# A change to a kernel

A Trainium2 kernel in raw Bass. Each change is traced through the code before it is run; then its result is given, and at the end why.

## The inputs

From the reference program:

~~~python
kernel_name = 'mk_early_fusion_d1_tok_img768_r4_5f6175'
~~~

The reference program's inputs, by name, type and shape:

~~~text
x: float32 [16, 224, 224, 3]
txt: float32 [16, 128, 192]
L0_tok_W: float32 [3840, 192]
L0_tok_b: float32 [192]
L0_attn_in_proj_w: float32 [16, 768, 192]
L0_attn_conv_w: float32 [16, 384, 1, 4]
L0_attn_conv_b: float32 [16, 384]
L0_attn_x_proj_w: float32 [16, 80, 384]
L0_attn_dt_proj_w: float32 [16, 384, 48]
L0_attn_dt_proj_b: float32 [16, 384]
L0_attn_A_log: float32 [16, 384, 16]
L0_attn_D: float32 [16, 384]
L0_attn_out_proj_w: float32 [16, 192, 384]
L0_attn_norm_w: float32 [16, 192]
L0_attn_final_norm_w: float32 [192]
L0_ffn_gate_weight: float32 [16, 192]
L0_ffn_Wg: float32 [16, 768, 192]
L0_ffn_Wu: float32 [16, 768, 192]
L0_ffn_Wd: float32 [16, 192, 768]
L0_ffn_Ws_g: float32 [384, 192]
L0_ffn_Ws_u: float32 [384, 192]
L0_ffn_Ws_d: float32 [192, 384]
~~~

## The kernel

This version passes the check below. Parts that the changes do not touch are left out, as marked.

~~~python
from contextlib import ExitStack
import numpy as np
import concourse.bass as bass
from concourse import mybir
ALU = mybir.AluOpType
ACT = mybir.ActivationFunctionType
F32 = mybir.dt.float32
BF16 = mybir.dt.bfloat16
F16 = mybir.dt.float16
I32 = mybir.dt.int32
U32 = mybir.dt.uint32
B = 16
# ... lines 13 to 17 left out
L = PATCHES + TXT
T = B * L
H = 192
HC = H // 2
I, N, R, KC, NL = 384, 16, 48, 4, 16
IT = I // 128
XROWS = 112
RB = R + 1
NQ = 4
# ... lines 27 to 33 stand in the diff
CAP = -(-T // E_N * 2)
FE, FS = 768, 384
EF, SF = FE // 128, FS // 128
CH = 8
CW = T // CH
TS = 108
TPL = L // TS
TPC = CW // TS
SL = CAP // TS
assert CAP == CW == TPC * TS and L == TPL * TS and CAP == SL * TS and CAP == 2 * L
BIAS = 32
def wait(eng, s, value):
    if not isinstance(value, int) or value > 0:
        eng.wait_ge(s, value)
# ... lines 48 to 53 left out
def reached(eng, s, count):
    if not isinstance(count, int) or count > 0:
        eng.wait_ge(s, count + BIAS)
def raise_counts(eng, *sems):
    for s in sems:
        eng.sem_inc(s, BIAS)
def embed(nc, cst, x_T, ins, raw_tables):
    patches, tok_w, tok_b, text, sel_raw, A_all = (
# ... lines 62 to 87 left out
    with ExitStack() as ctx:
        def sb(name, shape, dt=F32):
            return ctx.enter_context(nc.sbuf_tensor(name, shape, dt))
        def sem(name):
            return ctx.enter_context(nc.semaphore(name))
        w = sb("tok_w5", [HC, 5, 8, H])
# ... lines 94 to 100 stand in the diff
        s_x = [sem("s_x0"), sem("s_x1")]
        s_v = sem("s_v")
        s_mm = sem("s_mm")
        s_ev = sem("s_ev")
        s_cst = sem("s_cst")
        s_tab = sem("s_tab")
        with nc.Block() as block:
            @block.sync
            def _(sp):
                sp.dma_start(w[:, :, :, :].rearrange("p k c d -> p (k c d)"), tok_w).then_inc(s_w, 16)
                sp.dma_start(bias[:, :], tok_b).then_inc(s_w, 16)
                for i, (r, c, at, n, image) in enumerate(chunks):
                    wait(sp, s_mm, 2 * (i - 1))
# ... lines 114 to 140 left out
            def _(pe):
                pe.wait_ge(s_v, 20)
                for i, (r, c, at, n, image) in enumerate(chunks):
                    pe.wait_ge(s_x[i % 2], 16 * (i // 2 + 1))
                    for half in range(2):
                        wait(pe, s_ev, 2 * i + half - 3)
                        for kc in range(8):
# ... lines 148 to 150 left out
                            mm = pe.matmul(acc[:, 2 * (i % 2) + half, 0:n],
                                           wv[:, kc, edge_h + 2 * edge_w, half * HC:(half + 1) * HC],
                                           x_in[i % 2][:, kc, 0:n], start=(kc == 0), stop=(kc == 7))
                        mm.then_inc(s_mm, 1)
# ... lines 155 to 165 stand in the diff
                act.wait_ge(s_w, 32)
                for i, (r, c, at, n, image) in enumerate(chunks):
                    for half in range(2):
                        act.wait_ge(s_mm, 2 * i + half + 1)
                        out, shape = place(half, r, c, image)
                        src = acc[:, 2 * (i % 2) + half, 0:n]
                        if "r" in shape:
                            src = src.rearrange("p (b r c) -> p b r c", **shape)
                        elif "b" in shape:
                            src = src.rearrange("p (b c) -> p b c", **shape)
                        act.activation(out, src, ACT.Identity, bias=bias[:, half:half + 1]).then_inc(s_ev, 1)
def first_norm(nc, cst, x_T, h_rows):
    with ExitStack() as ctx:
        sq = ctx.enter_context(nc.sbuf_tensor("ln_sq", [HC, 2, L], F32))
        rs = ctx.enter_context(nc.sbuf_tensor("ln_rs", [HC, L], F32))
        ps = ctx.enter_context(nc.psum_tensor("ln_ps", [HC, 2, BANK], F32))
# ... lines 182 to 184 left out
        s_sq = ctx.enter_context(nc.semaphore("s_ln_squares"))
# ... lines 186 to 188 left out
        ones96 = cst["ones96"]
        with nc.Block() as block:
# ... lines 191 to 202 left out
            def _(pe):
                def step(b, centre=True, scale=True):
                    if centre:
                        after(pe, s_cen, 2 * b + 2)
                        for half in range(2):
                            mm = pe.matmul(ps[:, 0, 0:L], ones96[:, :], x_T[:, half, tokens(b + 1)],
                                           start=(half == 0), stop=(half == 1))
                        mm.then_inc(s_mean, 1)
                    if scale:
                        pe.wait_ge(s_sq, b + 1)
                        after(pe, s_rs, 2 * b)
                        for half in range(2):
                            mm = pe.matmul(ps[:, 1, 0:L], ones96[:, :], sq[:, half, :], start=(half == 0), stop=(half == 1))
# ... lines 216 to 219 left out
            def _(dve):
                def step(b, centre=True, scale=True):
# ... lines 222 to 227 left out
                    if scale:
                        after(dve, s_rs, 2 * b + 2)
                        for half in range(2):
                            dve.tensor_tensor(x_T[:, half, tokens(b)], x_T[:, half, tokens(b)], rs[:, :],
                                              ALU.mult).then_inc(s_out, 1)
# ... lines 233 to 236 left out
            def _(act):
                start_counts(act, s_rs)
                with act.Fori(0, B) as b:
# ... lines 240 to 242 left out
                    act.activation(sq[:, :, :], x_T[:, :, c], ACT.Square).then_inc(s_sq, 1)
                    after(act, s_var, b + 1)
                    after(act, s_out, 2 * b)
                    act.activation(rs[:, :], ps[:, 1, 0:L], ACT.Ln, bias=cst["eps"][0:HC, 0:1], scale=1.0 / H).then_inc(s_rs, 1)
                    after(act, s_rs, 2 * b + 1)
# ... lines 248 to 256 stand in the diff
        def sem(name):
            return ctx.enter_context(nc.semaphore(name))
        w_u = sb("w_u", [HC, 2, I])
# ... lines 260 to 265 left out
        A_cur = sb("A_cur", [128, IT * N])
        cb_cur = sb("cb_cur", [128, IT])
        nw_cur = sb("nw_cur", [HC, 2])
        A_all, cb_all, nw_all = params
# ... lines 270 to 272 left out
        u_raw = sb("u_raw", [128, IT, KC - 1 + L])
        u_pre = sb("u_pre", [128, IT, L])
        u_act = [sb(f"u_act{i}", [128, IT, L]) for i in range(2)]
# ... lines 276 to 294 stand in the diff
        y_ps = ps[:, 4:6, 0:YW]
        c_ps = ps[:, 6, 0:L]
        pj = ps[:, 7, 0:L]
        s_free = sem("s_free")
        s_exp = sem("s_exp")
        s_dbu = sem("s_dbu")
        s_scan = sem("s_scan")
        s_cbc = sem("s_cbc")
        s_prod = sem("s_prod")
        s_sum = sem("s_sum")
        s_skip = sem("s_skip")
        s_gate = sem("s_gate")
        s_out = sem("s_out")
        s_oev = sem("s_oev")
        s_sq = sem("s_sq")
        s_ss = sem("s_ss")
        s_lnss = sem("s_lnss")
        s_rstd = sem("s_rstd")
# ... lines 313 to 318 left out
        s_ua = sem("s_ua")
        s_xp = sem("s_xp")
        s_xpev = sem("s_xpev")
        s_dtp = sem("s_dtp")
        s_dtev = sem("s_dtev")
# ... lines 324 to 333 stand in the diff
        s_pA = sem("s_pA")
        s_pB = sem("s_pB")
# ... lines 336 to 341 stand in the diff
                                              sem("s_wd"))
        def cols(unit):
            if isinstance(unit, int):
                return slice(unit % B * L, unit % B * L + L)
            return bass.ds(unit % B * L, L)
        def layer(unit):
            return (unit if not isinstance(unit, int) else max(unit, 0)) // B
# ... lines 349 to 367 stand in the diff
            it, half, lo, hi = SKIPS[i]
            if i == 0:
                reached(pe, s_ua, u + 1)
                wait(pe, s_wd, 16 * (layer(u) + 1))
            at = half * YW + lo - it * L
            mm = pe.matmul(y_ps[:, half, lo:hi], w_d[:, it, :], u_act[par][:, it, at:at + hi - lo],
                           start=False, stop=False)
            if i == len(SKIPS) - 1:
                mm.then_inc(s_skip, 1)
        def te_z(pe, p, par, it):
            if it == 0:
                wait(pe, s_wz, 16 * (layer(p) + 1))
# ... lines 380 to 382 left out
            for c in range(2):
                mm = pe.matmul(pj, w_z[:, c, it * 128:it * 128 + 128], x_norm[par][:, c, :],
                               start=(c == 0), stop=(c == 1))
            mm.then_inc(s_z, 1)
        def te_out(pe, u, half, lone=False):
# ... lines 388 to 397 left out
            for it in range(IT):
                mm = pe.matmul(pj[0:HC, :], w_o[:, it, half * HC:(half + 1) * HC], y_gated[:, it, :],
                               start=False, stop=(it == IT - 1))
            mm.then_inc(s_out, 1)
        def te_u(pe, k, par, it, scan, b1):
# ... lines 403 to 413 left out
            for c in range(2):
                mm = pe.matmul(pj, w_u[:, c, it * 128:it * 128 + 128], x_norm[par][:, c, :],
                               start=(c == 0), stop=(c == 1))
            mm.then_inc(s_u, 1)
        def te_conv(pe, k, it):
# ... lines 419 to 423 left out
            for tap in range(KC):
                mm = pe.matmul(pj, w_cv[:, it * KC + tap, :], u_raw[:, it, tap:tap + L],
                               start=(tap == 0), stop=(tap == KC - 1))
            mm.then_inc(s_cv, 1)
        def te_ss(pe, j, b1):
# ... lines 429 to 433 left out
            for c in range(2):
                mm = pe.matmul(pj[0:HC, :], ones96[:, :], sq[:, c, :], start=(c == 0), stop=(c == 1))
            mm.then_inc(s_ss, 1)
        def te_xp(pe, k, par):
            reached(pe, s_cvev, 3 * k + 3)
            reached(pe, s_ua, k + 1)
            wait(pe, s_wx, 32 * (layer(k) + 1))
            for it in range(IT):
                mm = pe.matmul(pj[0:XROWS, :], w_x[:, it, :], u_act[par][:, it, :], start=(it == 0), stop=(it == IT - 1))
            mm.then_inc(s_xp, 1)
        def te_dt(pe, k, it):
            if it == 0:
                reached(pe, s_xpev, k + 1)
            else:
                reached(pe, s_dtev, 3 * k + it)
            pe.matmul(pj, w_dt[:, it * 128:it * 128 + 128], xp_rows[0:RB, :], start=True, stop=True).then_inc(s_dtp, 1)
# ... lines 450 to 468 stand in the diff
                    te_u(pe, k, par, n - 6, scan, b1)
                if n in (9, 10, 11) and a1:
                    te_conv(pe, k, n - 9)
                if n == 12 and a1:
# ... lines 473 to 486 stand in the diff
            act.copy(A_cur[:, :], pick(A_all, IT * N, u)).then_inc(s_pA, 1)
        def se_copy_cb(act, k):
            reached(act, s_cvev, 3 * k)
            act.copy(cb_cur[:, :], pick(cb_all, IT, k)).then_inc(s_pB, 1)
        def se_copy_nw(act, j):
            reached(act, s_xw, j)
            act.copy(nw_cur[:, :], pick(nw_all, 2, j)).then_inc(s_pN, 1)
        def se_z(act, p, it):
# ... lines 495 to 497 left out
            act.copy(z_pre[:, it, :], pj).then_inc(s_zev, 1)
        def se_out(act, u, half):
            reached(act, s_out, 2 * u + half + 1)
            act.sem_inc(s_held, 1)
# ... lines 502 to 522 left out
        def se_sq(act, j):
            reached(act, s_ss, j)
            act.sem_inc(s_held, 1)
            act.activation(sq[:, :, :], x_T[:, :, cols(j)], ACT.Square).then_inc(s_sq, 1)
        def se_log_ss(act, j):
            reached(act, s_ss, j + 1)
            reached(act, s_xn, j)
            act.activation(rstd[:, :], pj[0:HC, :], ACT.Ln, bias=cst["eps"][0:HC, 0:1], scale=1.0 / H).then_inc(s_lnss, 1)
        def se_rstd(act, j):
            reached(act, s_lnss, j + 1)
            act.activation(rstd[:, :], rstd[:, :], ACT.Exp, scale=-0.5).then_inc(s_rstd, 1)
        def se_weighted_x(act, j, par):
            reached(act, s_pN, j + 1)
            reached(act, s_z, 3 * (j - 1))
            act.sem_inc(s_held, 1)
            for c in range(2):
                ins = act.activation(x_norm[par][:, c, :], x_T[:, c, cols(j)], ACT.Copy, scale=nw_cur[:, c:c + 1])
# ... lines 540 to 573 stand in the diff
            if scan:
# ... lines 575 to 581 stand in the diff
                    se_softplus(act, p, 0)
                if n == 2:
                    act.preload_act_table_set(LOG_SET)
                    if b1:
                        se_softplus(act, p, 1)
                    se_log_ss(act, j)
                    act.preload_act_table_set(MAIN_SET)
                if n == 3:
                    se_rstd(act, j)
# ... lines 591 to 601 stand in the diff
                    se_weighted_x(act, j, other)
                if n in (6, 7) and scan:
                    se_out(act, u, n - 6)
                if n in (8, 9, 10) and a1:
# ... lines 606 to 608 left out
                if n in (11, 12, 13) and a1:
                    se_conv(act, k, n - 11)
                if n == 13 and a1:
                    se_silu(act, k, par, b1)
                if n == 14 and a1:
# ... lines 614 to 651 stand in the diff
            other = 1 - par
            for n in range(N):
# ... lines 654 to 675 stand in the diff
            pool.tensor_tensor(x_norm[par][:, :, :], x_norm[par][:, :, :],
                               rstd[:, :].unsqueeze(1).broadcast_to([HC, 2, L]), ALU.mult).then_inc(s_xn, 1)
# ... lines 678 to 703 stand in the diff
        def sp_store_b(sp, k, par):
            reached(sp, s_xpev, k + 1)
# ... lines 706 to 725 stand in the diff
            sp.dma_start(w_u[:, :, :].rearrange("p a b -> p (a b)"), at(weights["u"], HC, la)).then_inc(s_wu, 16)
        def load_wc(sp, la):
            sp.dma_start(w_cv[:, :, :].rearrange("p a b -> p (a b)"), at(weights["cv"], 128, la)).then_inc(s_wc, 16)
        def load_wd(sp, la):
            sp.dma_start(w_d[:, :, :].rearrange("p a b -> p (a b)"), at(weights["d"], 128, la)).then_inc(s_wd, 16)
        def load_wx(sp, la):
            sp.dma_start(w_x[:, :, :].rearrange("p a b -> p (a b)"), at(weights["x"], 128, la)).then_inc(s_wx, 16)
            sp.dma_start(w_dt[:, :], at(weights["dt"], RB, la)).then_inc(s_wx, 16)
        def load_wz(sp, la):
            sp.dma_start(w_z[:, :, :].rearrange("p a b -> p (a b)"), at(weights["z"], HC, la)).then_inc(s_wz, 16)
        def load_wo(sp, la):
            sp.dma_start(w_o[:, :, :].rearrange("p a b -> p (a b)"), at(weights["o"], 128, la)).then_inc(s_wo, 16)
# ... lines 738 to 746 left out
        with nc.Block() as block:
            @block.sync
            def _(sp):
# ... lines 750 to 756 left out
                with sp.Fori(0, NL) as la:
# ... lines 758 to 776 left out
                    def reload_z(q):
                        if q == 0:
                            reached(sp, s_z, 3 * (first + B))
                            sp.sem_inc(s_go, 1)
                            load_wz(sp, (la + 1) % NL)
                    def reload_d(q):
                        if q == 1:
                            reached(sp, s_skip, first + B)
                            sp.sem_inc(s_go, 1)
                            load_wd(sp, (la + 1) % NL)
                    sync_step(sp, first, 0, reload=reload_o)
# ... lines 788 to 790 left out
                            sync_step(sp, first + 2 * pair + par, par)
                    sync_step(sp, first + B - 4, 0)
                    sync_step(sp, first + B - 3, 1, reload=reload_u)
# ... lines 794 to 801 stand in the diff
                sp.wait_ge(s_wz, 16 * (NL + 1))
                sp.wait_ge(s_wd, 16 * (NL + 1))
                sp.wait_ge(s_wo, 16 * (NL + 1))
            @block.tensor
            def _(pe):
# ... lines 807 to 813 stand in the diff
                te_out(pe, UNITS, 0, lone=True)
                te_out(pe, UNITS, 1, lone=True)
# ... lines 816 to 822 stand in the diff
                all_units(scalar_step, act)
                se_dt(act, UNITS + 1, 1)
                se_dt(act, UNITS + 1, 2)
                se_out(act, UNITS, 0)
# ... lines 827 to 839 stand in the diff
                all_units(vector_step, dve)
                ve_product(dve, UNITS, -1)
                ve_gate(dve, UNITS, (UNITS - 1) % 2)
# ... lines 843 to 850 stand in the diff
                pool.memset(u_raw[:, :, 0:KC - 1], 0.0).then_inc(s_free, 1)
                pool.wait_ge(s_free, FREED)
                all_units(gpsimd_step, pool)
def shared_expert(nc, cst, x_T, h_rows, ins, n_rows, score_rows, out):
    ident, ones96 = cst["ident"], cst["ones96"]
    with ExitStack() as ctx:
        def sb(name, shape, dt=F32):
            return ctx.enter_context(nc.sbuf_tensor(name, shape, dt))
        def sem(name):
            return ctx.enter_context(nc.semaphore(name))
# ... lines 861 to 877 left out
        ps = ctx.enter_context(nc.psum_tensor("f_ps", [128, 8, BANK], F32))
# ... lines 879 to 883 left out
        s_sum = sem("f_sum")
        s_ln = sem("f_ln")
        s_sq = sem("f_sqd")
# ... lines 887 to 899 left out
        s_go = sem("f_go")
# ... lines 901 to 909 left out
        with nc.Block() as block:
# ... lines 911 to 943 left out
            def _(pe):
                def total(src, ready, count):
                    after(pe, ready, count)
                    for c in range(2):
                        mm = pe.matmul(p_sum, ones96[:, :], src[:, c, :], start=(c == 0), stop=(c == 1))
                    mm.then_inc(s_sum, 1)
                def gate_up(b, i, it):
                    after(pe, s_act, 6 * b + 2 * it)
                    j = (i + it) % 2
                    for w, p in ((w_g, p_g[j]), (w_u, p_u[j])):
                        for c in range(2):
                            mm = pe.matmul(p, w[:, c, it * 128:(it + 1) * 128], nrm[i][:, c, :],
# ... lines 956 to 1089 left out
def choose_tokens(nc, cst, ins, score_rows, index, weight):
    ident = cst["ident"]
    with ExitStack() as ctx:
        def sb(name, shape, dt=F32):
            return ctx.enter_context(nc.sbuf_tensor(name, shape, dt))
        def sem(name):
            return ctx.enter_context(nc.semaphore(name))
        same = sb("c_same", [128, 128])
        before = sb("c_before", [128, 128])
# ... lines 1099 to 1122 left out
        ps = ctx.enter_context(nc.psum_tensor("c_ps", [128, 8, BANK], F32))
# ... lines 1124 to 1130 left out
        s_sp = sem("c_split")
# ... lines 1132 to 1261 left out
def experts(nc, cst, ins, n_rows, index, weight, out):
    ident = cst["ident"]
    with ExitStack() as ctx:
        def sb(name, shape, dt=F32):
            return ctx.enter_context(nc.sbuf_tensor(name, shape, dt))
        def sem(name):
            return ctx.enter_context(nc.semaphore(name))
# ... lines 1269 to 1273 left out
        rows = [sb(f"e_rows{i}", [TS, SL, H]) for i in range(2)]
# ... lines 1275 to 1279 left out
        ps = ctx.enter_context(nc.psum_tensor("e_ps", [128, 8, BANK], F32))
# ... lines 1281 to 1293 left out
        s_go = sem("e_go")
# ... lines 1295 to 1299 left out
        with nc.Block() as block:
# ... lines 1301 to 1347 left out
            def _(pe):
                def turn(e, i, pair):
                    pe.wait_ge(s_row[i], 16 * SL * (pair + 1))
                    for t in range(SL):
                        after(pe, s_x, SL * e + t)
                        for c in range(2):
                            mm = pe.transpose(ps[0:HC, t % 2, c * TS:(c + 1) * TS], rows[i][:, t, c * HC:(c + 1) * HC],
                                              ident[0:TS, 0:TS])
                        mm.then_inc(s_tr, 1)
                def body(e, i, pair):
# ... lines 1358 to 1360 left out
                    for r in range(GU):
                        f, half = r // 2, r % 2
                        after(pe, s_act, GU * e + r)
                        for w, bank in ((w_g, 2), (w_u, 4)):
                            for c in range(2):
                                mm = pe.matmul(ps[:, bank + half, 0:L], w[i][:, c, f * 128:(f + 1) * 128],
# ... lines 1367 to 1369 left out
                    for t in range(SL):
                        after(pe, s_y, SL * e + t - 1 + SL)
                        for f in range(EF):
                            mm = pe.matmul(ps[0:TS, 6 + t % 2, 0:H], av[:, f, t * TS:(t + 1) * TS], w_d[i][:, f, :],
# ... lines 1374 to 1400 left out
            def _(dve):
                def body(e, i, pair):
                    for r in range(GU):
# ... lines 1404 to 1411 left out
                        dve.tensor_tensor(av[:, f, half * L:(half + 1) * L], gg[r % 2][:, :], ps[:, 4 + half, 0:L],
                                          ALU.mult).then_inc(s_act, 1)
                    dve.wait_ge(s_ix, 2 * e + 2)
                    after(dve, s_old, e)
                    for t in range(SL):
                        after(dve, s_dn, SL * e + t + 1 + SL)
                        dve.tensor_scalar(y[i][:, t, :], ps[0:TS, 6 + t % 2, 0:H], wt[i][:, t:t + 1], 0.5,
                                          ALU.mult, ALU.mult).then_inc(s_y, 1)
                start_counts(dve, s_act, s_gg, s_y)
                dve.sem_inc(s_act, 1)
                dve.sem_inc(s_gg, 1)
                dve.sem_inc(s_y, SL)
                pairs(dve, body)
# ... lines 1425 to 1430 stand in the diff
        def sb(name, shape, dt=F32):
# ... lines 1432 to 1438 stand in the diff
            x_T = stream.enter_context(nc.sbuf_tensor("x_T", [HC, 2, T], F32))
            with ExitStack() as scoped:
                tables = {name: scoped.enter_context(nc.sbuf_tensor("tab" + name, [rows, NL * width], F32))
                          for name, rows, width in (("A", 128, IT * N), ("cb", 128, IT), ("nw", HC, 2))}
# ... lines 1443 to 1449 stand in the diff
        choose_tokens(nc, cst, ins, score_rows, index, weight)
        experts(nc, cst, ins, n_rows, index, weight, out)
def halves(w):
    *lead, _, n = w.shape
    return np.moveaxis(w.reshape(*lead, 2, HC, n), -3, -2).reshape(*lead, HC, 2 * n)
def lay_out(a):
    x = a["x"].reshape(B, G, 2, HP, G, 2, HP, C_IN).transpose(2, 5, 3, 6, 7, 0, 1, 4)
# ... lines 1457 to 1461 left out
    patches = np.concatenate([p.reshape(HC, 8, -1) for p in parts], axis=2)
    tok_w = a["L0_tok_W"].reshape(2, HP, 2, HP, 5, C_IN, H).transpose(4, 0, 2, 1, 3, 5, 6)
    tok_w = tok_w.reshape(5, 8, HC, H).transpose(2, 0, 1, 3).reshape(HC, 5 * 8 * H)
    text = a["txt"].transpose(2, 0, 1).reshape(2, HC, B, TXT)
# ... lines 1466 to 1472 stand in the diff
        rows = np.arange(128)
        tiles[:, rows, :, :, rows] = w.reshape(NL, IT, 128, k).transpose(2, 0, 1, 3)
        return tiles
    in_T = a["L0_attn_in_proj_w"].transpose(0, 2, 1)
    xp = a["L0_attn_x_proj_w"]
    xp_pad = np.zeros((NL, XROWS, I), xp.dtype)
    xp_pad[:, 0:R], xp_pad[:, 64:64 + N], xp_pad[:, 96:96 + N] = xp[:, 0:R], xp[:, R + N:], xp[:, R:R + N]
    def k_tiles(w):
# ... lines 1481 to 1489 stand in the diff
    number = np.stack([token // 64, token % 64], axis=3).astype(f32).reshape(TS, TPC * 128 * 2)
    comb = np.array([[64, 0], [1, 0], [0, 1], [0, 1], [0, 1]], f32)
    return {
        "patches": patches, "tok_w": tok_w, "tok_b": a["L0_tok_b"].reshape(2, HC).T, "text": text,
        "tab_A": tab_A, "tab_cb": channels(a["L0_attn_conv_b"][:, :, None]),
        "tab_nw": a["L0_attn_norm_w"].reshape(NL, 2, HC).transpose(2, 0, 1).reshape(HC, NL * 2),
# ... lines 1496 to 1499 left out
        "w_dt": np.concatenate([a["L0_attn_dt_proj_w"].transpose(0, 2, 1), a["L0_attn_dt_proj_b"][:, None, :]],
                               axis=1).reshape(NL * RB, I),
        "w_o": k_tiles(a["L0_attn_out_proj_w"].transpose(0, 2, 1)).reshape(NL * 128, IT * H),
        "fw": a["L0_attn_final_norm_w"].reshape(2, HC).T,
        "w_gate": halves(a["L0_ffn_gate_weight"].T),
        "ws_g": halves(a["L0_ffn_Ws_g"].T), "ws_u": halves(a["L0_ffn_Ws_u"].T), "ws_d": k_tiles(a["L0_ffn_Ws_d"].T),
# ... lines 1506 to 1512 stand in the diff
    }
def kernel(**inputs):
    import concourse.bacc as bacc
    from concourse.bass_utils import run_bass_kernel_spmd
    nc = bacc.Bacc("TRN2", target_bir_lowering=False, num_devices=1)
    arrays = {k: np.ascontiguousarray(v) for k, v in lay_out({k: np.asarray(v) for k, v in inputs.items()}).items()}
    ins = {k: nc.dram_tensor("in_" + k, v.shape, mybir.dt.from_np(v.dtype), kind="ExternalInput").ap()
# ... lines 1520 to 1524 left out
~~~

## The check

Each version is built for the chip and then run in the instruction-level simulator with its race detector on. The run must end, and the outputs must be finite and agree with the reference within bounds. A version can fail by a data race, a semaphore race, a deadlock, NaN or inf, wrong values, a read of memory that it has not written, or a refusal by the build. The simulator fills memory that was never written with NaN and refuses most reads of bytes that still belong to an earlier tile.

## Change 1, to the kernel above

~~~diff
--- before.py
+++ after.py
@@ -27,7 +27,9 @@
 UNITS = B * NL
 BANK = 512
 YW = IT * L // 2
-RING = 4
+NR = 4
+RING = 8
+DRING = 4
 EPS = 1e-5
 HALF_ULP = 2.0 ** -24
 E_N = 16
@@ -94,7 +96,6 @@
         wv = sb("tok_wv", [HC, 8, 4, H])
         bias = sb("tok_bias", [HC, 2])
         x_in = [sb(f"patch_in{i}", [HC, 8, NX]) for i in range(2)]
-        sel_f = sb("sel_f", [80, N * 128])
         acc = ctx.enter_context(nc.psum_tensor("tok_acc", [HC, 4, BANK], F32))
         s_w = sem("s_tokw")
         s_txt = sem("s_txt")
@@ -155,11 +156,11 @@
             @block.scalar
             def _(act):
                 act.dma_start(cst["ident"][:, :], ins["ident"]).then_inc(s_cst, 16)
-                act.dma_start(sel_f[:, :], sel_raw).then_inc(s_cst, 16)
+                act.dma_start(cst["sel_c"][64:80, :, :].rearrange("p q m -> p (q m)"), sel_raw).then_inc(s_cst, 16)
+                act.dma_start(cst["fold"][:, :], ins["fold"]).then_inc(s_cst, 16)
                 for name in ("A", "cb", "nw"):
                     act.dma_start(raw_tables[name][:, :], ins["tab_" + name]).then_inc(s_cst, 16)
-                act.wait_ge(s_cst, 80)
-                act.copy(cst["sel_c"][:, :, :].rearrange("p n m -> p (n m)"), sel_f[:, :])
+                act.wait_ge(s_cst, 96)
                 act.activation(A_all[:, :], A_all[:, :], ACT.Exp).then_inc(s_tab, 1)
                 act.wait_ge(s_tab, 1)
                 act.mul(A_all[:, :], A_all[:, :], -1.0)
@@ -248,9 +249,9 @@
                     act.activation(rs[:, :], rs[:, :], ACT.Exp, scale=-0.5).then_inc(s_rs, 1)
 MAIN_SET = "exp_and_others"
 LOG_SET = "natural_log"
-FREED = 2 + RING + 2 + 1 + 1 + RING + 2 + 1 + 1
-def run_layers(nc, cst, x_T, params, weights, b_rows):
-    ident, ones96, sel_c = cst["ident"], cst["ones96"], cst["sel_c"]
+FREED = 2 + RING + 1 + 1 + 2 + 1 + 1
+def run_layers(nc, cst, x_T, params, weights, b_rows, dt_rows, dtu_rows):
+    ident, ones96, sel_c, fold = cst["ident"], cst["ones96"], cst["sel_c"], cst["fold"]
     with ExitStack() as ctx:
         def sb(name, shape, dt=F32):
             return ctx.enter_context(nc.sbuf_tensor(name, shape, dt))
@@ -276,19 +277,17 @@
         z_pre = sb("z_pre", [128, IT, L])
         z_act = [sb(f"z_act{i}", [128, IT, L]) for i in range(2)]
         xp_rows = sb("xp_rows", [XROWS, L])
-        dt_pos = sb("dt_pos", [128, IT, L])
         exp_x = sb("exp_x", [128, IT, L])
-        log_w = sb("log_w", [128, IT, L])
         one_e = sb("one_e", [128, IT, L])
-        c_rest = sb("c_rest", [48, L])
-        c_split = [sb(f"c_split{i}", [80, L], BF16) for i in range(2)]
-        dt = [sb(f"dt{i}", [128, IT, L]) for i in range(2)]
-        dtu = [sb(f"dtu{i}", [128, IT, L]) for i in range(2)]
+        c_rows = [sb(f"c_rows{i}", [80, L]) for i in range(2)]
+        dt = sb("dt", [128, IT, L])
+        dtu = sb("dtu", [128, IT, L])
+        dt_rep = sb("dt_rep", [128, NR, IT, L])
+        dtu_rep = sb("dtu_rep", [128, NR, IT, L])
         y_gated = sb("y_gated", [128, IT, L])
-        b_bc = sb("b_bc", [128, N, L])
-        dbu = [sb(f"dbu{i}", [128, IT, L]) for i in range(RING)]
+        b_rep = sb("b_rep", [128, NQ, L])
+        dbu = [sb(f"dbu{i}", [128, IT, L]) for i in range(DRING)]
         h = [sb(f"h{i}", [128, IT, L]) for i in range(RING)]
-        hc = [sb(f"hc{i}", [128, IT, L]) for i in range(RING)]
         ps = ctx.enter_context(nc.psum_tensor("ps", [128, 8, BANK], F32))
         ps_flat = ps[:, :, :].rearrange("p b c -> p (b c)")
         decay = [ps_flat[:, 0:IT * L], ps_flat[:, 2 * BANK:2 * BANK + IT * L]]
@@ -324,10 +323,7 @@
         s_sp = sem("s_sp")
         s_d1 = sem("s_d1")
         s_dt = sem("s_dt")
-        s_chi = sem("s_chi")
-        s_cr = sem("s_cr")
-        s_cmid = sem("s_cmid")
-        s_clo = sem("s_clo")
+        s_cq = sem("s_cq")
         s_z = sem("s_z")
         s_zev = sem("s_zev")
         s_za = sem("s_za")
@@ -336,6 +332,9 @@
         s_pN = sem("s_pN")
         s_bst = sem("s_bst")
         s_bq = [sem(f"s_bq{q}") for q in range(NQ)]
+        s_dst = [sem("s_dst_dt"), sem("s_dst_dtu")]
+        s_dtr = [sem(f"s_dtr{r}") for r in range(NR)]
+        s_dur = [sem(f"s_dur{r}") for r in range(NR)]
         s_held = sem("s_held")
         s_go = sem("s_go")
         s_wu, s_wx, s_wz, s_wo, s_wc, s_wd = (sem("s_wu"), sem("s_wx"), sem("s_wz"), sem("s_wo"), sem("s_wc"),
@@ -349,19 +348,20 @@
         def pick(table, width, unit):
             la = layer(unit) % NL
             return table[:, la * width:(la + 1) * width] if isinstance(la, int) else table[:, bass.ds(la * width, width)]
-        def te_bcast(pe, u, par, n):
-            if n == 0:
-                reached(pe, s_clo, u + 1)
-            reached(pe, s_prod, 16 * u + n + 1)
-            pe.matmul(c_ps, sel_c[:, n, :], c_split[par][:, :], start=True, stop=True).then_inc(s_cbc, 1)
-        def te_sum(pe, u, n):
-            reached(pe, s_prod, 16 * u + n + 2)
-            if n == 0:
+        def te_bcast(pe, u, par, q):
+            if q == 0:
+                reached(pe, s_cq, u + 1)
+            reached(pe, s_prod, 16 * u + 4 * q + 1)
+            pe.matmul(c_ps, sel_c[64:80, q, :], c_rows[par][64:80, :], start=True, stop=True).then_inc(s_cbc, 1)
+        def te_sum(pe, u, q):
+            reached(pe, s_prod, 16 * u + 4 * q + 5)
+            if q == 0:
                 reached(pe, s_gate, u + 1)
-            src = hc[n % RING][:, :, :].rearrange("p i t -> p (i t)")
             for half in range(2):
-                mm = pe.matmul(y_ps[:, half, :], ident[:, :], src[:, half * YW:(half + 1) * YW],
-                               start=(n == 0), stop=(n % N == N - 1))
+                for r in range(NR):
+                    src = h[(4 * q + r) % RING][:, :, :].rearrange("p i t -> p (i t)")
+                    mm = pe.matmul(y_ps[32 * r:32 * r + 32, half, :], fold[:, :], src[:, half * YW:(half + 1) * YW],
+                                   start=(q == 0), stop=(q % NQ == NQ - 1))
             mm.then_inc(s_sum, 1)
         SKIPS = ((0, 0, 0, L), (1, 0, L, YW), (1, 1, 0, 2 * L - YW), (2, 1, 2 * L - YW, YW))
         def te_skip(pe, u, par, i):
@@ -450,19 +450,19 @@
         def tensor_step(pe, u, par, scan=True, a1=True, b1=True):
             p, k, j = u + 1, u + 2, u + 3
             for n in range(N):
-                if scan:
-                    te_bcast(pe, u, par, n)
-                    if n != 1:
-                        te_sum(pe, u, n - 1)
+                if scan and n % 4 == 1:
+                    te_bcast(pe, u, par, n // 4)
+                if scan and n == 1:
+                    te_sum(pe, u, -1)
+                if scan and n in (6, 10, 14):
+                    te_sum(pe, u, n // 4 - 1)
                 if n == 0:
                     te_ss(pe, j, b1)
                 if n in (1, 2, 3) and b1:
                     te_z(pe, p, 1 - par, n - 1)
-                if n == 1 and scan:
-                    te_sum(pe, u, 0)
-                if n in (2, 3) and scan:
-                    te_skip(pe, u, par, 2 * n - 4)
-                    te_skip(pe, u, par, 2 * n - 3)
+                if n in (8, 9) and scan:
+                    te_skip(pe, u, par, 2 * n - 16)
+                    te_skip(pe, u, par, 2 * n - 15)
                 if n in (4, 5) and scan:
                     te_out(pe, u, n - 4)
                 if n in (6, 7, 8) and a1:
@@ -473,14 +473,15 @@
                     te_xp(pe, k, par)
                 if n in (13, 14, 15) and a1:
                     te_dt(pe, k, n - 13)
-        def se_decay(act, u, par, n):
-            if n == 0:
-                reached(act, s_dt, 3 * u + 2)
+        def se_decay(act, u, s):
+            if s == 0:
                 reached(act, s_pA, u + 1)
-            reached(act, s_scan, 16 * u + n - 1)
+            if s < NR:
+                wait(act, s_dtr[s], 16 * (u + 1))
+            reached(act, s_scan, 16 * u + s - 1)
             for it in range(IT):
-                ins = act.activation(decay[n % 2][:, it * L + 1:(it + 1) * L], dt[par][:, it, 1:L], ACT.Exp,
-                                     scale=A_cur[:, it * N + n:it * N + n + 1])
+                ins = act.activation(decay[s % 2][:, it * L + 1:(it + 1) * L], dt_rep[:, s % NR, it, 1:L], ACT.Exp,
+                                     scale=A_cur[:, it * N + s:it * N + s + 1])
             ins.then_inc(s_exp, 1)
         def se_copy_A(act, u):
             reached(act, s_exp, 16 * u)
@@ -540,34 +541,30 @@
             ins.then_inc(s_xw, 1)
         def se_xp(act, k):
             reached(act, s_xp, k + 1)
-            reached(act, s_cr, k)
             wait(act, s_bst, 16 * k)
             act.activation(xp_rows[:, :], pj[0:XROWS, :], ACT.Identity, bias=ident[0:XROWS, R:R + 1]).then_inc(s_xpev, 1)
         def se_dt(act, k, it):
             reached(act, s_dtp, 3 * k + it + 1)
             if it == 0:
                 reached(act, s_sp, 3 * k)
-                reached(act, s_dt, 3 * k - 2)
+                wait(act, s_dst[0], 16 * k)
             act.activation(exp_x[:, it, :], pj, ACT.Abs)
-            act.activation(dt_pos[:, it, :], pj, ACT.Relu).then_inc(s_dtev, 1)
+            act.activation(dt[:, it, :], pj, ACT.Relu).then_inc(s_dtev, 1)
         def se_softplus(act, p, step):
             if step == 0:
                 reached(act, s_dtev, 3 * p + 3)
                 act.activation(exp_x[:, :, :], exp_x[:, :, :], ACT.Exp, scale=-1.0).then_inc(s_sp, 1)
             elif step == 1:
                 reached(act, s_sp, 3 * p + 1)
-                reached(act, s_dt, 3 * p - 1)
-                act.activation(log_w[:, :, :], exp_x[:, :, :], ACT.Ln, bias=cst["one"][:, 0:1]).then_inc(s_sp, 1)
+                wait(act, s_dst[1], 16 * p)
+                act.activation(dtu[:, :, :], exp_x[:, :, :], ACT.Ln, bias=cst["one"][:, 0:1]).then_inc(s_sp, 1)
             else:
                 reached(act, s_d1, p)
                 act.activation(one_e[:, :, :], exp_x[:, :, :], ACT.Identity, bias=cst["one"][:, 0:1]).then_inc(s_sp, 1)
-        def se_chi(act, p, par):
+        def se_c_rows(act, p, par):
             reached(act, s_xpev, p + 1)
-            reached(act, s_cbc, 16 * p - 16)
-            act.copy(c_split[par][64:80, :], xp_rows[64:80, :]).then_inc(s_chi, 1)
-        def se_cmid(act, p, par):
-            reached(act, s_cr, p + 1)
-            act.copy(c_split[par][32:48, :], c_rest[32:48, :]).then_inc(s_cmid, 1)
+            reached(act, s_cbc, 4 * p - 4)
+            act.copy(c_rows[par][64:80, :], xp_rows[64:80, :]).then_inc(s_cq, 1)
         def scalar_step(act, u, par, scan=True, a1=True, b1=True):
             p, k, j = u + 1, u + 2, u + 3
             other = 1 - par
@@ -575,7 +572,7 @@
                 se_copy_A(act, u)
             for n in range(N):
                 if scan:
-                    se_decay(act, u, par, n)
+                    se_decay(act, u, n)
                 if n in (0, 1) and b1:
                     se_dt(act, p, n + 1)
                 if n == 1 and b1:
@@ -591,11 +588,9 @@
                     se_copy_nw(act, j)
                 if n == 3 and b1:
                     se_softplus(act, p, 2)
-                    se_chi(act, p, other)
+                    se_c_rows(act, p, other)
                 if n in (3, 4, 5) and b1:
                     se_z(act, p, n - 3)
-                if n == 5 and b1:
-                    se_cmid(act, p, other)
                 if n == 5 and a1:
                     se_copy_cb(act, k)
                 if n == 6:
@@ -614,38 +609,30 @@
                     se_xp(act, k)
                 if n == 15 and a1:
                     se_dt(act, k, 0)
-        def ve_scan(dve, u, n):
-            reached(dve, s_exp, 16 * u + n + 1)
-            reached(dve, s_dbu, 16 * u + n + 1)
-            reached(dve, s_prod, 16 * u + n - 2)
-            dve.tensor_tensor_scan(h[n % RING][:, :, :].rearrange("p i t -> p (i t)"), decay[n % 2],
-                                   dbu[n % RING][:, :, :].rearrange("p i t -> p (i t)"),
+        def ve_scan(dve, u, s):
+            reached(dve, s_exp, 16 * u + s + 1)
+            reached(dve, s_dbu, 16 * u + s + 1)
+            if s % 4 == 0:
+                reached(dve, s_sum, 4 * u + s // 4 - 1)
+            dve.tensor_tensor_scan(h[s % RING][:, :, :].rearrange("p i t -> p (i t)"), decay[s % 2],
+                                   dbu[s % DRING][:, :, :].rearrange("p i t -> p (i t)"),
                                    0.0, ALU.mult, ALU.add).then_inc(s_scan, 1)
-        def ve_product(dve, u, n):
-            reached(dve, s_cbc, 16 * u + n + 1)
-            reached(dve, s_scan, 16 * u + n + 1)
-            reached(dve, s_sum, 16 * u + n - 2)
-            dve.tensor_tensor(hc[n % RING][:, :, :], h[n % RING][:, :, :],
+        def ve_product(dve, u, s):
+            if s % 4 == 0:
+                reached(dve, s_cbc, 4 * u + s // 4 + 1)
+            reached(dve, s_scan, 16 * u + s + 1)
+            dve.tensor_tensor(h[s % RING][:, :, :], h[s % RING][:, :, :],
                               c_ps.unsqueeze(1).broadcast_to([128, IT, L]), ALU.mult).then_inc(s_prod, 1)
         def ve_gate(dve, u, par):
-            reached(dve, s_sum, 16 * u + 1)
+            reached(dve, s_sum, 4 * u + 1)
             reached(dve, s_za, u)
             reached(dve, s_out, 2 * u)
             dve.tensor_tensor(y_gated[:, :, :].rearrange("p i t -> p (i t)").rearrange("p (a b) -> p a b", a=2),
                               y_ps, z_act[par][:, :, :].rearrange("p i t -> p (i t)").rearrange("p (a b) -> p a b", a=2),
                               ALU.mult).then_inc(s_gate, 1)
-        def ve_c_rest(dve, p, par):
-            reached(dve, s_chi, p + 1)
-            reached(dve, s_clo, p)
-            dve.tensor_tensor(c_rest[32:48, :], xp_rows[64:80, :], c_split[par][64:80, :],
-                              ALU.subtract).then_inc(s_cr, 1)
-        def ve_c_low(dve, p, par):
-            reached(dve, s_cmid, p + 1)
-            dve.tensor_tensor(c_split[par][0:16, :], c_rest[32:48, :], c_split[par][32:48, :],
-                              ALU.subtract).then_inc(s_clo, 1)
         def ve_log_error(dve, p):
             reached(dve, s_sp, 3 * p + 3)
-            dve.scalar_tensor_tensor(out=log_w[:, :, :], in0=one_e[:, :, :], scalar=-1.0, in1=log_w[:, :, :],
+            dve.scalar_tensor_tensor(out=dtu[:, :, :], in0=one_e[:, :, :], scalar=-1.0, in1=dtu[:, :, :],
                                      op0=ALU.add, op1=ALU.subtract).then_inc(s_d1, 1)
         def vector_step(dve, u, par, scan=True, a1=True, b1=True):
             p = u + 1
@@ -654,22 +641,19 @@
                 if scan:
                     ve_scan(dve, u, n)
                     ve_product(dve, u, n - 1)
-                if n == 1 and scan:
+                if n == 2 and scan:
                     ve_gate(dve, u, other)
-                if n == 3 and b1:
-                    ve_c_rest(dve, p, other)
                 if n == 4 and b1:
                     ve_log_error(dve, p)
-                if n == 6 and b1:
-                    ve_c_low(dve, p, other)
-        def ge_dbu(pool, u, par, n):
-            if n == 0:
-                reached(pool, s_dt, 3 * (u + 1))
-            if n % (N // NQ) == 0:
-                wait(pool, s_bq[n // (N // NQ)], 16 * (u + 1))
-            reached(pool, s_scan, 16 * u + n - 3)
-            pool.tensor_tensor(dbu[n % RING][:, :, :], dtu[par][:, :, :],
-                               b_bc[:, n, :].unsqueeze(1).broadcast_to([128, IT, L]), ALU.mult).then_inc(s_dbu, 1)
+        def ge_dbu(pool, u, s):
+            q, r = s // NR, s % NR
+            if s < NR:
+                wait(pool, s_dur[r], 16 * (u + 1))
+            if r == 0:
+                wait(pool, s_bq[q], 16 * (u + 1))
+            reached(pool, s_scan, 16 * u + s + 1 - DRING)
+            pool.tensor_tensor(dbu[s % DRING][:, :, :], dtu_rep[:, r, :, :],
+                               b_rep[:, q, :].unsqueeze(1).broadcast_to([128, IT, L]), ALU.mult).then_inc(s_dbu, 1)
         def ge_x_norm(pool, j, par):
             reached(pool, s_rstd, j + 1)
             reached(pool, s_xw, j + 1)
@@ -678,26 +662,24 @@
         def ge_dt(pool, p, par, step):
             if step == 0:
                 reached(pool, s_sp, 3 * p + 1)
-                reached(pool, s_exp, 16 * p - 16)
-                pool.tensor_tensor(dt[par][:, :, :], dt_pos[:, :, :], exp_x[:, :, :], ALU.add).then_inc(s_dt, 1)
+                pool.tensor_tensor(dt[:, :, :], dt[:, :, :], exp_x[:, :, :], ALU.add).then_inc(s_dt, 1)
             elif step == 1:
                 reached(pool, s_dt, 3 * p + 1)
                 reached(pool, s_d1, p + 1)
-                pool.tensor_tensor(dt[par][:, :, :], dt[par][:, :, :], log_w[:, :, :], ALU.subtract).then_inc(s_dt, 1)
+                pool.tensor_tensor(dt[:, :, :], dt[:, :, :], dtu[:, :, :], ALU.subtract).then_inc(s_dt, 1)
             else:
                 reached(pool, s_dt, 3 * p + 2)
                 reached(pool, s_ua, p + 1)
-                pool.tensor_tensor(dtu[par][:, :, :], dt[par][:, :, :], u_act[par][:, :, :], ALU.mult).then_inc(s_dt, 1)
+                pool.tensor_tensor(dtu[:, :, :], dt[:, :, :], u_act[par][:, :, :], ALU.mult).then_inc(s_dt, 1)
         def gpsimd_step(pool, u, par, scan=True, a1=True, b1=True):
             p = u + 1
             for n in range(N):
                 if scan:
-                    ge_dbu(pool, u, par, n)
-                if n == 2 and b1:
+                    ge_dbu(pool, u, n)
+                if n == 5 and b1:
                     ge_dt(pool, p, 1 - par, 0)
-                if n == 6 and b1:
+                if n == 7 and b1:
                     ge_dt(pool, p, 1 - par, 1)
-                if n == 8 and b1:
                     ge_dt(pool, p, 1 - par, 2)
                 if n == 10:
                     ge_x_norm(pool, u + 3, 1 - par)
@@ -706,20 +688,56 @@
             for q in range(NQ):
                 wait(sp, s_bq[q], 16 * (k - 1))
             sp.dma_start(b_rows[par], xp_rows[96:112, :]).then_inc(s_bst, 16)
+        def sp_load_b(sp, u, par, q):
+            reached(sp, s_dbu, 16 * u + 4 * (q + 1))
+            sp.sem_inc(s_go, 1)
+            wait(sp, s_bst, 16 * (u + 2))
+            sp.dma_start(b_rep[:, q, :], b_rows[1 - par, 4 * q:4 * q + 4, :].unsqueeze(1).broadcast_to([4, 32, L])
+                         ).then_inc(s_bq[q], 16)
+        def sp_store_dt(sp, p, which):
+            reached(sp, s_dt, 3 * p + 2 + which)
+            for s in (s_dur if which else s_dtr):
+                wait(sp, s, 16 * p)
+            src, rows = ((dt, dt_rows), (dtu, dtu_rows))[which]
+            sp.dma_start(rows, src[:, :, :].rearrange("p i t -> p (i t)")).then_inc(s_dst[which], 16)
+        def sp_load_dt(sp, u, r):
+            reached(sp, s_exp, 16 * u + 12 + r + 1)
+            sp.sem_inc(s_go, 1)
+            wait(sp, s_dst[0], 16 * (u + 2))
+            sp.dma_start(dt_rep[:, r, :, :].rearrange("p i t -> p (i t)"),
+                         dt_rows[32 * r:32 * r + 32, :].unsqueeze(0).broadcast_to([4, 32, IT * L])).then_inc(s_dtr[r], 16)
+        def sp_load_dtu(sp, u, r):
+            reached(sp, s_dbu, 16 * u + 12 + r + 1)
+            sp.sem_inc(s_go, 1)
+            wait(sp, s_dst[1], 16 * (u + 2))
+            sp.dma_start(dtu_rep[:, r, :, :].rearrange("p i t -> p (i t)"),
+                         dtu_rows[32 * r:32 * r + 32, :].unsqueeze(0).broadcast_to([4, 32, IT * L])).then_inc(s_dur[r], 16)
         def sync_step(sp, u, par, scan=True, a1=True, b1=True, reload=None):
+            p = u + 1
             for q in range(NQ):
-                if b1:
-                    reached(sp, s_dbu, 16 * u + (q + 1) * (N // NQ))
-                    sp.sem_inc(s_go, 1)
-                    wait(sp, s_bst, 16 * (u + 2))
-                    nq = N // NQ
-                    sp.dma_start(b_bc[:, q * nq:(q + 1) * nq, :].rearrange("p n t -> p (n t)"),
-                                 b_rows[1 - par, q * nq:(q + 1) * nq, :].rearrange("n t -> (n t)").partition_broadcast(128)
-                                 ).then_inc(s_bq[q], 16)
-                if reload:
+                if b1 and q < 3:
+                    sp_load_b(sp, u, par, q)
+                if b1 and q == 1:
+                    sp_store_dt(sp, p, 0)
+                    sp_store_dt(sp, p, 1)
+                if reload and q < 2:
                     reload(q)
-                if q == 2 and a1:
-                    sp_store_b(sp, u + 2, par)
+            if b1:
+                for r in range(NR):
+                    sp_load_dtu(sp, u, r)
+                sp_load_b(sp, u, par, 3)
+                for r in range(2):
+                    sp_load_dt(sp, u, r)
+            if reload:
+                reload(2)
+            if b1:
+                sp_load_dt(sp, u, 2)
+            if a1:
+                sp_store_b(sp, u + 2, par)
+            if b1:
+                sp_load_dt(sp, u, 3)
+            if reload:
+                reload(3)
         def at(weight, rows, la):
             return weight[la * rows:(la + 1) * rows] if isinstance(la, int) else weight[bass.ds(la * rows, rows)]
         def load_wu(sp, la):
@@ -794,8 +812,8 @@
                     sync_step(sp, first + B - 2, 0, reload=reload_z)
                     sync_step(sp, first + B - 1, 1, reload=reload_d)
                 sp.wait_ge(s_bst, 16 * (UNITS + 2))
-                for q in range(NQ):
-                    sp.wait_ge(s_bq[q], 16 * (UNITS + 1))
+                for s in s_bq + s_dtr + s_dur + s_dst:
+                    sp.wait_ge(s, 16 * (UNITS + 1))
                 sp.wait_ge(s_wu, 16 * (NL + 1))
                 sp.wait_ge(s_wc, 16 * (NL + 1))
                 sp.wait_ge(s_wx, 32 * (NL + 1))
@@ -807,7 +825,7 @@
                 raise_counts(pe, s_skip, s_cbc, s_sum, s_u, s_cv, s_out, s_ss, s_xp, s_dtp, s_z)
                 pe.wait_ge(s_free, FREED)
                 for half in range(2):
-                    pe.matmul(y_ps[:, half, :], ident[:, :], hc[0][:, :, :].rearrange("p i t -> p (i t)")[:, 0:YW],
+                    pe.matmul(y_ps[:, half, :], ident[:, :], h[0][:, :, :].rearrange("p i t -> p (i t)")[:, 0:YW],
                               start=True, stop=False)
                 all_units(tensor_step, pe)
                 te_sum(pe, UNITS, -1)
@@ -816,7 +834,7 @@
             @block.scalar
             def _(act):
                 raise_counts(act, s_xw, s_exp, s_pA, s_pB, s_pN, s_ur, s_cvev, s_ua, s_za, s_xpev, s_dtev, s_sp,
-                             s_chi, s_cmid, s_oev, s_sq, s_lnss, s_rstd, s_zev)
+                             s_cq, s_oev, s_sq, s_lnss, s_rstd, s_zev)
                 act.preload_act_table_set(MAIN_SET)
                 act.wait_ge(s_free, FREED)
                 se_sq(act, 0)
@@ -827,13 +845,11 @@
                 se_out(act, UNITS, 1)
             @block.vector
             def _(dve):
-                raise_counts(dve, s_scan, s_prod, s_gate, s_d1, s_cr, s_clo)
+                raise_counts(dve, s_scan, s_prod, s_gate, s_d1)
                 for d in decay:
                     dve.memset(d, 0.0).then_inc(s_free, 1)
                 for i in range(RING):
                     dve.memset(h[i][:, :, :], 0.0).then_inc(s_free, 1)
-                for i in range(2):
-                    dve.memset(c_split[i][:, :], 0.0).then_inc(s_free, 1)
                 dve.memset(c_ps, 0.0).then_inc(s_free, 1)
                 dve.memset(y_ps, 0.0).then_inc(s_free, 1)
                 dve.wait_ge(s_free, FREED)
@@ -843,8 +859,6 @@
             @block.gpsimd
             def _(pool):
                 raise_counts(pool, s_dbu, s_dt, s_xn)
-                for i in range(RING):
-                    pool.memset(hc[i][:, :, :], 0.0).then_inc(s_free, 1)
                 for i in range(2):
                     pool.memset(z_act[i][:, :, :], 0.0).then_inc(s_free, 1)
                 pool.memset(y_gated[:, :, :], 0.0).then_inc(s_free, 1)
@@ -1425,6 +1439,8 @@
 def program(nc, ins, out):
     h_rows = nc.dram_tensor("h_rows", (HC, 2 * T), F32, kind="Internal").ap()
     b_rows = nc.dram_tensor("b_rows", (2, N, L), F32, kind="Internal").ap()
+    dt_rows = nc.dram_tensor("dt_rows", (128, IT * L), F32, kind="Internal").ap()
+    dtu_rows = nc.dram_tensor("dtu_rows", (128, IT * L), F32, kind="Internal").ap()
     n_rows = nc.dram_tensor("n_rows", (T, H), F32, kind="Internal").ap()
     score_rows = nc.dram_tensor("score_rows", (E_N, T), F32, kind="Internal").ap()
     with ExitStack() as ctx:
@@ -1432,7 +1448,7 @@
             return ctx.enter_context(nc.sbuf_tensor(name, shape, dt))
         cst = {
             "ident": sb("ident", [128, 128]), "ones96": sb("ones96", [HC, HC]),
-            "sel_c": sb("sel_c", [80, N, 128], BF16), "eps": sb("eps", [128, 1]),
+            "sel_c": sb("sel_c", [80, NQ, 128]), "fold": sb("fold", [128, 32]), "eps": sb("eps", [128, 1]),
             "one": sb("one", [128, 1]),
         }
         with ExitStack() as stream:
@@ -1443,7 +1459,8 @@
                 embed(nc, cst, x_T, ins, tables)
                 first_norm(nc, cst, x_T, h_rows)
                 weights = {k: ins["w_" + k] for k in ("u", "z", "cv", "x", "dt", "d", "o")}
-                run_layers(nc, cst, x_T, [tables[k] for k in ("A", "cb", "nw")], weights, b_rows)
+                run_layers(nc, cst, x_T, [tables[k] for k in ("A", "cb", "nw")], weights, b_rows, dt_rows,
+                           dtu_rows)
             shared_expert(nc, cst, x_T, h_rows, ins, n_rows, score_rows, out)
         index = sb("index", [TS, E_N * SL], U32)
         weight = sb("weight", [TS, E_N * SL])
@@ -1466,7 +1483,7 @@
     def channels(w):
         return w.reshape(NL, IT, 128, -1).transpose(2, 0, 3, 1).reshape(128, -1)
     conv = a["L0_attn_conv_w"].reshape(NL, I, KC)
-    tab_A = a["L0_attn_A_log"].reshape(NL, IT, 128, N).transpose(2, 0, 1, 3).reshape(128, -1)
+    tab_A = a["L0_attn_A_log"].reshape(NL, IT, NR, 32, NQ, 4).transpose(5, 3, 0, 1, 4, 2).reshape(128, -1)
     def on_diagonal(w):
         k = w.shape[2]
         tiles = np.zeros((NL, 128, IT, k, 128), w.dtype)
@@ -1481,9 +1498,9 @@
         *lead, k, n = w.shape
         return np.moveaxis(w.reshape(*lead, k // 128, 128, n), -3, -2).reshape(*lead, 128, k // 128 * n)
     f32 = np.float32
-    sel = np.zeros((80, N, 128), f32)
+    sel = np.zeros((N, NQ, 4, 32), f32)
     for n in range(N):
-        sel[[n, 32 + n, 64 + n], n, :] = 1
+        sel[n, n // 4, n % 4, :] = 1
     e_of, c_of = np.arange(128) // CH, np.arange(128) % CH
     same = (e_of[:, None] == e_of[None, :])
     token = (c_of[None, None, :] * CW + np.arange(TPC)[None, :, None] * TS + np.arange(TS)[:, None, None])
@@ -1506,7 +1523,7 @@
         "we_g": halves(a["L0_ffn_Wg"].transpose(0, 2, 1)).reshape(E_N * HC, 2 * FE),
         "we_u": halves(a["L0_ffn_Wu"].transpose(0, 2, 1)).reshape(E_N * HC, 2 * FE),
         "we_d": k_tiles(a["L0_ffn_Wd"].transpose(0, 2, 1)).reshape(E_N * 128, EF * H),
-        "ident": np.eye(128, dtype=f32), "sel_c": sel.reshape(80, N * 128),
+        "ident": np.eye(128, dtype=f32), "sel_c": sel.reshape(N, NQ * 128), "fold": np.tile(np.eye(32, dtype=f32), (4, 1)),
         "same": same.astype(f32), "before": (same & (c_of[:, None] < c_of[None, :])).astype(f32),
         "iota": np.broadcast_to(np.arange(1, CAP + 1), (TS, CAP)).astype(np.float16),
         "number": number, "comb": comb,
~~~

### Trace

1. The hunks, in order.
- Constants: `NR = 4`, `RING = 8` (slots of h), `DRING = 4` (slots of dbu).
- embed: `sel_f` goes. Two DMAs write `sel_c[64:80]` and `fold`. The wait on s_cst becomes 96.
- FREED becomes 2+8+1+1+2+1+1.
- run_layers buffers: c_split, c_rest, hc, dt_pos, log_w and b_bc go. c_rows, dt_rep, dtu_rep and b_rep come. dt and dtu become single.
- Semaphores: s_chi, s_cr, s_cmid, s_clo go. s_cq, s_dst, s_dtr, s_dur come.
- TensorE: te_bcast and te_sum now run once per group q. The skips move to n = 8, 9.
- ScalarE: se_decay reads dt_rep. The softplus writes dt and dtu. se_c_rows replaces the split.
- VectorE: the product is in place in h. The waits on s_sum and s_cbc now count groups. The gate is at n = 2.
- GpSimd: ge_dbu reads the replicas. ge_dt moves to n = 5 and 7.
- Sync: dt and dtu are stored to DRAM and loaded back replicated.
- Memsets, tab_A, sel and fold are laid out anew.

2. Startup counts. s_cst gets ident, sel, fold and three tables, so 6 * 16 = 96, which equals the wait. s_free gets decay 2, h 8, c_ps 1, y_ps 1, z_act 2, y_gated 1, u_raw 1 = 16. FREED is 16. The prologue matmul into y_ps reads h[0], which VectorE's memset has written before FREED is met.

3. Layout. Table A is reshaped (NL, IT, NR, 32, NQ, 4) and transposed to (4, 32, NL, IT, NQ, NR). The partition is 32*state + channel, and the free index is it*16 + 4q + r. With s = 4q + r this is the `it * N + s` of se_decay. b_rep takes rows 4q..4q+3, each 32 times, which agrees. `sel[n, n // 4, n % 4, :] = 1` sends C row 4q+a to partitions 32a..32a+31. fold adds the four states into 32 channels, and te_sum puts them at partitions 32r. The values are consistent.

4. PSUM flags. In te_sum at q = 0, four matmuls per half use start=True, one per quadrant, 32 output partitions each. The Trainium skill's PSUM page says that a first_mm clears the bank only on the quadrants written, so none clears another's bits. The skips (start=False) come at n = 8, 9, behind te_sum(0) at n = 6. For q = -1, `q % NQ` is 3 and the slots are (-4+r) % 8 = 4..7, the same as for q = 3.

5. Operands of te_bcast. lhsT and rhs are both at partitions 64..79, both fp32, K = 16. c_rows[64:80] is written by se_c_rows from xp_rows[64:80]. The wait `reached(pe, s_cq, u + 1)` orders it.

6. Which count does each product carry? vector_step issues ve_scan(n), then ve_product(n-1), starting with s = -1. So product(u, s) is number 16u + s + 2. te_bcast(q) waits for 16u+4q+1, product 4q-1, so c_ps is no longer read when it is rewritten. te_sum(q) waits for 16u+4q+5, product 4q+3, the last of its four slots. Both are exact.

7. Which count does each sum carry? Each te_sum increments once. In unit u, te_sum(-1) comes at n = 1, then q = 0, 1, 2 at n = 6, 10, 14. So te_sum(u, q) is number 4u + q + 2. ve_gate agrees: it wants te_sum(-1) and waits for 4u + 1.

8. Does the scan wait long enough before it reuses a slot of h? Scan s writes h[s % 8], last used by s - 8, whose group is q - 2. The sum that reads it is number 4u + (q-2) + 2 = 4u + q. The code waits `reached(dve, s_sum, 4 * u + s // 4 - 1)`, which is 4u + q - 1. At u = 0, s = 8, the wait is for 1, te_sum(-1), while te_sum(0), number 2, reads h[0..3]. The printed wait is one short. The old wait for hc, 16u+n-2, was exact for sum(n-4), numbered 16u+(n-4)+2.

9. Does something else order scan(0, 8) behind te_sum(0)? Its direct waits are exp 9 and dbu 9. VectorE has by then issued product(6), whose group waited for `s_cbc` 2, te_bcast(1) at TensorE n = 5. te_sum(0) is issued later, at n = 6. ScalarE before decay(8) has done se_out at n = 6, 7, waiting for te_out from n = 4, 5. se_weighted_x waits for te_z from n = 1..3. The te_u results from n = 6 on are consumed at ScalarE n = 8, after decay(8) in that loop body. GpSimd before dbu(8) has waited on scan, s_dur, s_bq, s_sp, s_d1 and s_ua, and those lead to no TensorE work of n = 6. The gate at n = 2 reaches only sum 4u+1. No printed line gives the edge.

10. Do other trips show the same? scan(u, 12) needs sum 4u+3 and waits for 4u+2. ScalarE's conv at n = 11 reaches te_conv at n = 9, before te_sum(1) at n = 10. scan(u+1, 0) needs 4u+4 and waits for 4u+3. decay(0) precedes the se_dt(1) that would carry an edge from te_dt at n = 14. scan(u, 4) needs group -1, number 4u+1, and the gate at n = 2 supplies it. So three of four groups are open.

11. Sync traffic. load_dt(u, r) waits for exp 16u+13+r, decay 12+r, the last reader of dt_rep slot r. load_dtu does likewise with s_dbu. Both loads wait for the completed store through s_dst at 16(u+2). store_dt waits for s_dtr or s_dur 16p, the earlier loads of the rows. se_dt waits for s_dst[0] 16k before Relu rewrites dt, and softplus step 1 waits for s_dst[1] 16p before it rewrites dtu. These close.

12. Deadlock? sp_store_dt at q = 1 wants s_dt 3p+3, made by GpSimd at n = 7, whose dbu(7) needs no load later in this sync step. The tail loads need dbu up to 16 and exp up to 16, and all their producers run on this unit's data. sp_store_b needs xpev of k from ScalarE n = 14. No cycle shows.

13. Space. In units of IT*L*4 bytes, h grows by four, dt_rep and dtu_rep add eight, and hc, dt_pos, log_w, one dt and one dtu leave (eight). b_bc shrinks by 12 rows of L, which is four such units. The net is near zero. The DMA operands [4, 32, L] against [128, L] have equal element counts. Whether the builder takes differing ranks is not shown, so a small chance of refusal remains.

14. Weighing. The only fault found is the reuse of h: VectorE's scan at s = 8 writes h[0] while TensorE's te_sum(0) may still be reading it. Nothing orders the two on any schedule, and it arises in the first scanned unit. The forecast is a report of a data race on h, ahead of any comparison of values.

Verdict before the run: it fails with a data race (chance of passing: 6 in 100).

### Result

The version failed with a data race.

~~~text
RaceCondition: Single-core race (core 0)
WRITE(dt) without proper synchronization with prior op READ(dt) which is Pool instruction #14, but this WRITE is only synchronized with Pool instructions through #13.
Prior Instruction I-3212 :  PL TensorTensor wait:S[s_ua]>=33 out=[dt.float32@dtu_set:[[972, 128], [1, 972]]] in=[dt.float32@dt_set:[[972, 128], [1, 972]], dt.float32@u_act0_set:[[972, 128], [1, 972]]] op=AluOpType.mult  update:S[s_dt]++1
Current Instruction I-2261 : ACT Activation out=[dt.float32@dt_set:[[972, 128], [1, 324]]] in=[dt.float32@ps_set+3584:[[4096, 128], [1, 324]], 0, 1, 0] func=ActivationFunctionType.Relu  update:S[s_dtev]++1
~~~

## Trying a fix

The message's READ is step 2 of `ge_dt`, `dtu = dt * u_act`; its `s_ua` bound 33 is `p + 1 + BIAS`, so p = 0. The WRITE is the Relu of `se_dt(act, 1, 0)`. Its added `wait(act, s_dst[0], 16 * k)` covers the dt store, issued at `s_dt` 3p+2, after step 1. Step 2 raises `s_dt` to 3p+3 and stays uncovered: synchronized through Pool #13, not #14. With dt now single, ScalarE needs `s_dt` 3k besides the store. Waiting in `se_dt` is the direct cure. A second slip, found by steps 8 to 10: `ve_scan` waits for sum 4u+q-1, while `te_sum` of group q-2, which reads the reused slots of h, is number 4u+q. The -1 goes.

~~~diff
--- before.py
+++ after.py
@@ -548,4 +548,5 @@
             if it == 0:
                 reached(act, s_sp, 3 * k)
+                reached(act, s_dt, 3 * k)
                 wait(act, s_dst[0], 16 * k)
             act.activation(exp_x[:, it, :], pj, ACT.Abs)
@@ -614,5 +615,5 @@
             reached(dve, s_dbu, 16 * u + s + 1)
             if s % 4 == 0:
-                reached(dve, s_sum, 4 * u + s // 4 - 1)
+                reached(dve, s_sum, 4 * u + s // 4)
             dve.tensor_tensor_scan(h[s % RING][:, :, :].rearrange("p i t -> p (i t)"), decay[s % 2],
                                    dbu[s % DRING][:, :, :].rearrange("p i t -> p (i t)"),
~~~

`se_dt(k, 0)` at n = 15 now follows Pool's step 2 of unit k-1, done at n = 7, so no cycle arises. Scan 4q waits for `te_sum(q-2)`, at TensorE n = 4q-2, whose products precede the scan; the next sum needs product 4q-1, issued after it, so the count cannot run ahead. No space changes. The risk is another fault hidden behind the first, in left-out waits for the moved skips or in values, but the printed waits count out. Chance of passing: 82 in 100.

The patched version passed the check.

The run confirms that the check finds neither fault in the patched version, which was not run on a chip. The `s_dt` wait cures the reported race. The `s_sum` hunk was not tested alone, and no message showed its race, though the counts bear it out. At each scan 4q the `s_sum` wait now counts one more sum. The try places `te_sum(q-2)` at TensorE n = 4q-2; for q = 1 the sum is `te_sum(-1)`, which the code issues at n = 1, and the argument about the count holds there too. The single dt, the ring of eight and the replicas all stay.

## Why change 1 failed

A buffer's next writer has to be ordered after every reader of the old contents. A DMA store's completion proves its own transfer and what was waited for before it was issued, here the steps of `ge_dt` through step 1.

In the passing kernel the Relu wrote `dt_pos`, whose only reader was step 0, and `reached(act, s_dt, 3 * k - 2)` covered it. In scanning steps another chain covers step 2: `se_decay` at n = 15 waits for scan 13, hence dbu 13, which Pool issues after step 2. That chain is missing where nothing scans, as in the step with u = -1.

The rule for h is the same: the wait has to count the sum that reads the slots about to be rewritten. Before the change `hc` held the products, under a wait exact for the sum four back.

The overview of the Trainium skill calls unsynced concurrent access to the same memory a real hazard. A chip could multiply overwritten values, depending on timing; this was not run.

The trace in hindsight. The forecast was right that a data race would be reported, but by another cause: steps 8 to 10 rest on h, while the message names dt.

Step 11 is false where it says "These close" of a list that includes "se_dt waits for s_dst[0] 16k before Relu rewrites dt". That semaphore proves `s_dt` 3k-1, whereas the last read of dt raises it to 3k. Step 14 is false where it forecasts a report on h; the trace had missed the race on dt.

The h finding recounts correctly, and the patched version has `4 * u + s // 4`; no message shows that race itself. Step 9's search for another edge met left-out lines in `te_out`, `te_z` and `te_u`. The patched version passes, which settles step 13's doubt about the operands and space.

To carry over. When a double-buffered tile becomes single and a DMA's completion semaphore guards its rewrite, list every other reader and check that each is ordered before the rewrite, by what the store waited for or by another wait, also in prologue steps where the scan's waits are absent.
